# A change to a kernel

A Trainium2 kernel in raw Bass. Each change is traced through the code before it is run; then its result is given, and at the end why.

## The inputs

From the reference program:

~~~python
kernel_name = 'mk_gps_d2_gnn_r8_3b41a7'
~~~

The reference program's inputs, by name, type and shape:

~~~text
x: float32 [1250, 512]
src: int32 [20000]
dst: int32 [20000]
L0_gnn_W_self: float32 [512, 512]
L0_gnn_W_neigh: float32 [512, 512]
L0_gnn_bias: float32 [512]
L0_gnn_gamma: float32 [512]
L0_gnn_beta: float32 [512]
L0_mix_W_v: float32 [512, 512]
L0_mix_W_theta: float32 [512, 512]
L0_ffn_Wq: float32 [512, 1024]
L0_ffn_bq: float32 [1024]
L0_ffn_keys: float32 [8, 2, 256, 64]
L0_ffn_w_down: float32 [65536, 512]
L0_ffn_w_up: float32 [65536, 512]
L1_gnn_W_qkv: float32 [1536, 512]
L1_gnn_b_qkv: float32 [1536]
L1_gnn_W_ff: float32 [512, 512]
L1_gnn_b_ff: float32 [512]
L1_mix_w_qkv: float32 [1536, 512]
L1_mix_w_out: float32 [512, 512]
L1_mix_b_out: float32 [512]
L1_ffn_gw1: float32 [512, 256]
L1_ffn_gb1: float32 [256]
L1_ffn_gw2: float32 [256, 8]
L1_ffn_gb2: float32 [8]
L1_ffn_we1: float32 [8, 512, 1024]
L1_ffn_be1: float32 [8, 1024]
L1_ffn_we2: float32 [8, 1024, 512]
L1_ffn_be2: float32 [8, 512]
~~~

## The kernel

This version passes the check below. Parts that the changes do not touch are left out, as marked.

~~~python
from contextlib import ExitStack
import concourse.bass as bass
from concourse import mybir
F32 = mybir.dt.float32
F32R = mybir.dt.float32r
BF16 = mybir.dt.bfloat16
F16 = mybir.dt.float16
I32 = mybir.dt.int32
U32 = mybir.dt.uint32
U16 = mybir.dt.uint16
ALU = mybir.AluOpType
ACT = mybir.ActivationFunctionType
AX = mybir.AxisListType.X
P = 128
N = 1250
NT = -(-N // P)
NP = NT * P
TAIL = N - (NT - 1) * P
D = 512
KC = D // P
E = 20000
EPAIR = 250
EC = EPAIR // 2
NG = E // EPAIR
HEADS = 8
NKEYS = 256
TOPK = 8
EXP = 8
HID = 1024
HC = HID // P
SPLIT = 4
EPS = 1e-5
NEG = -1e30
CHUNKS = [(0, 512), (512, 512), (1024, 256)]
class Core:
    def __init__(self, nc, ctx, ins, out):
        self.nc, self.ctx, self.ins, self.out = nc, ctx, ins, out
        self.x = ctx.enter_context(nc.sbuf_tensor("x_rows", [P, NT, D], F32))
        self.xnT = ctx.enter_context(nc.sbuf_tensor("xnT", [P, KC, NP], F32))
        self.ident = ctx.enter_context(nc.sbuf_tensor("ident", [P, P], F32))
        self.shares = nc.dram_tensor("edge_shares", (NT, P, NT, P), F32, kind="Internal").ap()
        self.qk_parts = nc.dram_tensor("qk_parts", (2 * HEADS, 2, D // HEADS, NP), F32, kind="Internal").ap()
        self.masks = nc.dram_tensor("edge_masks", (NT, P, NP), BF16, kind="Internal").ap()
        self.counts = nc.dram_tensor("edge_counts", (NT, P, NP), U16, kind="Internal").ap()
# ... lines 45 to 56 left out
class RowStats:
    def __init__(self, c, st, tag):
        sb = lambda n, s: st.enter_context(c.nc.sbuf_tensor(tag + n, s, F32))
# ... lines 60 to 62 left out
    def moments(self, dve, part):
# ... lines 64 to 70 left out
        dve.tensor_scalar(self.rstd[:, lo:hi], self.mv[:, lo:hi, 1], EPS, None, ALU.add).then_inc(self.s_mv, 1)
# ... lines 72 to 81 left out
def wait_alone(c, eng, sem, value):
    eng.wait_ge(sem, value)
    if c.passed is None:
        c.stage += 1
        c.passed = c.sem(f"passed{c.stage}")
    eng.sem_inc(c.passed, 1)
def column(t):
    return bass.ds(t * P, P)
def stage_prepare(c, keep, ahead):
    nc, ins = c.nc, c.ins
    neigh, kv = keep
    ws, keys, bias, gamma = ahead
    with ExitStack() as st:
        sb = lambda n, s, d=F32: st.enter_context(nc.sbuf_tensor(n, s, d))
        ps = lambda n, s: st.enter_context(nc.psum_tensor(n, s, F32))
        wv, wth, wn = sb("wv", [P, KC, D]), sb("wth", [P, KC, D]), sb("wn", [P, KC, D])
        rows, beta = sb("rows", [P, 2, D]), sb("beta", [P, D])
        norm = RowStats(c, st, "p_")
        gram, m1 = sb("gram", [P, KC, D]), sb("m1", [P, KC, D])
        xsum, xbar, ones = sb("xsum", [P, KC]), sb("xbar", [P, KC, P]), sb("ones", [P, P])
        edge_i, edge_f = sb("edge_i", [NG, 2, EPAIR], I32), sb("edge_f", [NG, 2, EPAIR])
        ends = sb("ends", [NG, 2])
        edges = sb("edges", [EC, 4, 2 * NG])
        shifted = sb("shifted", [EC, 2, 2 * NG])
        row = sb("row", [1, 6, NT * NG], F16)
        group_i, group_id = sb("group_i", [1, NG], I32), sb("group_id", [1, NG])
        tile_i, tile_lo, tile_hi = sb("tile_i", [P, NT], I32), sb("tile_lo", [P, NT]), sb("tile_hi", [P, NT])
# ... lines 109 to 123 stand in the diff
            sp.dma_start(edge_i[:, 0, :], ins["src"].rearrange("(g e) -> g e", g=NG)).then_inc(s["edges_in"], 16)
            sp.dma_start(edge_i[:, 1, :], ins["dst"].rearrange("(g e) -> g e", g=NG)).then_inc(s["edges_in"], 16)
            for name, lo, hi in (("x0", 0, SPLIT), ("x", SPLIT, NT - 1)):
                sp.dma_start(c.x[:, lo:hi, :], ins["x"][lo * P:hi * P, :].rearrange("(t p) d -> p t d", p=P)).then_inc(s[name], 16)
            sp.wait_ge(s["tail"], 1)
            sp.dma_start(c.x[0:TAIL, NT - 1, :], ins["x"][(NT - 1) * P:N, :]).then_inc(s["x"], 16)
            for w, name in ((wv, "W_vT"), (wth, "W_thetaT"), (wn, "W_neighT")):
                sp.dma_start(w[:, :, :], ins[name].rearrange("(k p) n -> p k n", p=P)).then_inc(s["w"], 16)
            sp.dma_start(beta[:, :], ins["beta"].partition_broadcast(P)).then_inc(s["w"], 16)
            sp.dma_start(ws[:, :, :], ins["W_selfT"].rearrange("(k p) n -> p k n", p=P)).then_inc(s["ahead"], 16)
            for dst, name in ((bias, "bias"), (gamma, "gamma")):
# ... lines 135 to 148 stand in the diff
        def _(pool):
            pool.memset(c.x[96:P, NT - 1, :], 0.0).then_inc(s["tail"], 1)
            pool.wait_ge(s["tail"], 1)
            pool.memset(c.ident[:, :], 0.0).then_inc(s["id0"], 1)
            pool.wait_ge(s["id0"], 1)
            pool.affine_select(out=c.ident[:, :], in_=c.ident[:, :], compare_op=ALU.not_equal, fill=1.0,
                               base=0, pattern=[[-1, P]], channel_multiplier=1).then_inc(s["id"], 1)
            pool.memset(ones[:, :], 1.0).then_inc(s["ones"], 1)
            pool.memset(zero[:, :], 0.0).then_inc(s["zero"], 1)
            pool.iota(group_i[:, :], pattern=[[1, NG]], base=0, channel_multiplier=0).then_inc(s["const"], 1)
            pool.iota(tile_i[:, :], pattern=[[P, NT]], base=0, channel_multiplier=0).then_inc(s["const"], 1)
            pool.iota(node_i[:, :], pattern=[[1, NP]], base=0, channel_multiplier=0).then_inc(s["const"], 1)
            pool.wait_ge(s["const"], 3)
# ... lines 162 to 174 stand in the diff
            dve.tensor_copy(edge_f[:, :, :], edge_i[:, :, :]).then_inc(s["edge_f"], 1)
            dve.drain()
            dve.tensor_reduce(ends[:, 0:1], edge_f[:, 1, :], AX, ALU.min)
            dve.tensor_reduce(ends[:, 1:2], edge_f[:, 1, :], AX, ALU.max).then_inc(s["ends"], 1)
            dve.wait_ge(s["edge_tr"], 1)
            dve.memset(edges[:, :, NG:2 * NG], -2.0 * NP)
            dve.tensor_copy(edges[:, :, 0:NG], psT[0:EC, 0, 0:4 * NG].rearrange("p (a g) -> p a g", a=4)).then_inc(s["edges"], 1)
            r = [row[0:1, i, :].rearrange("p (t g) -> p t g", t=NT) for i in range(6)]
            lowest = row[0:1, 4, 0:NG].unsqueeze(1).to_broadcast([1, NT, NG])
            highest = row[0:1, 5, 0:NG].unsqueeze(1).to_broadcast([1, NT, NG])
            gid = group_id[0:1, :].unsqueeze(1).to_broadcast([1, NT, NG])
            dve.tensor_copy(row[0:1, 4, 0:NG], psT[0:1, 1, 0:NG])
            dve.tensor_copy(row[0:1, 5, 0:NG], psT[0:1, 1, NG:2 * NG]).then_inc(s["edges"], 1)
            dve.wait_ge(s["x0"], 16)
            norm.moments(dve, 0)
            for b in range(2):
                norm.normalise(dve, b, rows[:, b, :]).then_inc(s["rows"], 1)
            dve.wait_ge(s["x"], 32)
            norm.moments(dve, 1)
            with dve.Fori(1, NT // 2) as j:
                for b in range(2):
                    dve.wait_ge(s["gram"], j * 2 + b)
                    norm.normalise(dve, j * 2 + b, rows[:, b, :]).then_inc(s["rows"], 1)
# ... lines 198 to 203 left out
            dve.tensor_tensor(r[2], r[0], r[1], ALU.mult)
            dve.drain()
            dve.scalar_tensor_tensor(out=r[0], in0=r[2], scalar=-1000.0, in1=gid, op0=ALU.mult, op1=ALU.add)
            dve.scalar_tensor_tensor(out=r[1], in0=gid, scalar=1.0, in1=r[2], op0=ALU.add, op1=ALU.mult)
# ... lines 208 to 211 left out
            dve.tensor_scalar(bounds_f[:, 2, :], bounds_f[:, 0, :], 0.0, 1000.0, ALU.is_lt, ALU.mult)
            dve.drain()
            dve.tensor_tensor(bounds_f[:, 0, :], bounds_f[:, 0, :], bounds_f[:, 2, :], ALU.add)
# ... lines 215 to 217 left out
            dve.tensor_scalar(many_u[:, :], bounds_f[:, 3, :], 1.0, 1.0, ALU.max, ALU.add)
            dve.drain()
            dve.tensor_scalar(bounds[:, NT:2 * NT], many_u[:, :], 1, None, ALU.logical_shift_right)
            dve.tensor_copy(bounds[:, 0:NT], bounds_f[:, 0, :]).then_inc(s["bounds"], 1)
            dve.wait_ge(s["tdone"], NT)
            dve.tensor_reduce(xsum[:, :], c.xnT[:, :, :], AX, ALU.add)
            dve.wait_ge(s["ones"], 1)
            dve.drain()
# ... lines 226 to 267 stand in the diff
            with act.Fori(0, NT // 2) as j:
                for b in range(2):
# ... lines 270 to 282 stand in the diff
                    n = min(4, NT - 4 * g)
                    act.wait_ge(s["turned"], t * 3 + (g + 1))
                    act.activation(shareT[:, 4 * g:4 * g + n, :], psT[:, g % 2, 0:n * P].rearrange("p (a n) -> p a n", a=n),
                                   ACT.Copy).then_inc(s["turned_out"], 1)
# ... lines 287 to 298 stand in the diff
            with act.Fori(1, NT // 2) as j:
                for b in range(2):
                    counts(j * 2 + b, b)
                    turned(j * 2 + (b - 2))
                    shares(j * 2 + (b - 1), 1 - b)
            turned(NT - 2)
            shares(NT - 1, 1)
            turned(NT - 1)
            for t in range(NT):
                act.wait_ge(s["near"], t + 1)
                act.activation(neigh[:, t, :], psB[:, t % 2, :], ACT.Copy).then_inc(s["nout"], 1)
            act.wait_ge(s["nout"], NT)
        @block.tensor
        def _(pe):
            pe.wait_ge(s["id"], 1)
            pe.wait_ge(s["edge_f"], 1)
            for a in range(4):
                pe.transpose(psT[0:EC, 0, a * NG:(a + 1) * NG], edge_f[:, a // 2, a % 2 * EC:(a % 2 + 1) * EC],
                             c.ident[0:NG, 0:NG])
            pe.wait_ge(s["ends"], 1)
            for a in range(2):
                mm = pe.matmul(psT[0:1, 1, a * NG:(a + 1) * NG], ends[:, a:a + 1], c.ident[0:NG, 0:NG], start=True, stop=True)
            mm.then_inc(s["edge_tr"], 1)
            pe.wait_ge(s["edges"], 2)
            pe.sem_inc(s["gram"], 1)
            def tile(t, b, first):
                pe.wait_ge(s["rows"], t + 1)
                if not first:
                    pe.wait_ge(s["tdone"], t - 1)
                for k in range(KC):
# ... lines 329 to 335 stand in the diff
                tile(b, b, True)
            with pe.Fori(1, NT // 2) as j:
# ... lines 338 to 378 stand in the diff
                pe.wait_ge(s["share"], t + 1)
                for g in range(3):
                    pe.wait_ge(s["turned_out"], t * 3 + (g - 1) if g else t * 3)
                    for a in range(4 * g, min(4 * g + 4, NT)):
                        mm = pe.transpose(psT[:, g % 2, a % 4 * P:(a % 4 + 1) * P], share[:, a * P:(a + 1) * P], c.ident[:, :])
                    mm.then_inc(s["turned"], 1)
            count(0, 0)
            count(1, 1)
            with pe.Fori(1, NT // 2) as j:
                for b in range(2):
                    count(j * 2 + b, b)
# ... lines 390 to 401 stand in the diff
                for k in range(KC):
                    mm = pe.matmul(psB[:, t % 2, :], c.xnT[:, k, t * P:(t + 1) * P], wn[:, k, :], start=k == 0, stop=k == KC - 1)
                mm.then_inc(s["near"], 1)
# ... lines 405 to 411 stand in the diff
    ws, keys, bias, gamma = ahead
    with ExitStack() as st:
        sb = lambda n, s, d=F32: st.enter_context(nc.sbuf_tensor("m_" + n, s, d))
        ps = lambda n, s: st.enter_context(nc.psum_tensor("m_" + n, s, F32))
        ring = sb("ring", [P, RING, 2 * D])
        wq, bq = sb("wq", [P, KC, HEADS * P]), sb("bq", [P, HEADS])
        share, h_sum = sb("share", [P, NT, P]), sb("h_sum", [P, D])
# ... lines 419 to 429 left out
        rows_at = sb("rows_at", [P, HEADS, TOPK], U32)
        lowest, expo, total = sb("lowest", [P, HEADS]), sb("expo", [P, HEADS, TOPK]), sb("total", [P, HEADS])
        inner, part, rtotal = sb("inner", [P, 2, TOPK]), sb("part", [P, 2, TOPK]), sb("rtotal", [P, 2])
        psT, psQ, psS, acc, psH = ps("psT", [P, D]), ps("psQ", [P, 2, D]), ps("psS", [P, 2, D]), ps("acc", [P, D]), ps("psH", [P, 2, D])
        names = ("w", "number0", "number", "share_in", "layer", "moments", "root", "x1", "moments1", "root1",
                 "coming", "tr", "xT", "q", "qT", "score", "scored", "best", "found", "soft", "inner", "diag", "slot_free", "x2")
        s = {n: c.sem("m_" + n) for n in names}
        s_land = [c.sem(f"m_landed{i}") for i in range(RING)]
# ... lines 438 to 440 left out
        def _(sp):
            sp.dma_start(share[:, :, :], c.shares[0].rearrange("p a n -> p a n")).then_inc(s["share_in"], 16)
            sp.dma_start(wq[:, :, :], ins["Wq"].rearrange("(k p) n -> p k n", p=P)).then_inc(s["w"], 16)
            sp.dma_start(bq[:, :], ins["bqT"]).then_inc(s["w"], 16)
            for t in range(1, NT):
                sp.wait_ge(s["layer"], t)
                sp.dma_start(share[:, :, :], c.shares[t].rearrange("p a n -> p a n")).then_inc(s["share_in"], 16)
        @block.gpsimd
        def _(pool):
            pool.iota(number_i[:, :], pattern=[[1, TOPK]], base=0, channel_multiplier=0).then_inc(s["number0"], 1)
# ... lines 451 to 457 stand in the diff
                    for k in range(TOPK):
                        nth = (t * HEADS + h) * TOPK + k
# ... lines 460 to 467 stand in the diff
                for i in range(2):
                    dve.max(top[:, i, b, :], psS[:, i, NKEYS * b:NKEYS * (b + 1)])
            dve.drain()
            for b in range(2):
                for i in range(2):
                    find = dve.max_index(top_at[:, i, b, :], top[:, i, b, :], psS[:, i, NKEYS * b:NKEYS * (b + 1)])
            find.then_inc(s["scored"], 1)
        def choose(dve, q):
            h = q % STEPS * 2
            dve.tensor_tensor(pairs[:, :, :, :], top[:, 0, :, :].unsqueeze(3).to_broadcast([P, 2, TOPK, TOPK]),
                              top[:, 1, :, :].unsqueeze(2).to_broadcast([P, 2, TOPK, TOPK]), ALU.add)
# ... lines 479 to 483 left out
            dve.tensor_scalar(lowest[:, h:h + 2], best[:, h:h + 2, 0], -1.0, None, ALU.mult).then_inc(s["best"], 1)
# ... lines 485 to 500 left out
            dve.scalar_tensor_tensor(out=rows_at[:, h:h + 2, :], in0=chosen[:, 0:2, :], scalar=float(NKEYS), in1=chosen[:, 2:4, :],
                                     op0=ALU.mult, op1=ALU.add).then_inc(s["found"], 1)
# ... lines 503 to 508 left out
        def use(dve, t, h):
            b = h % 2
            for k in range(TOPK):
                nth = (t * HEADS + h) * TOPK + k
                slot = nth % RING
# ... lines 514 to 582 left out
        def _(act):
# ... lines 584 to 589 left out
            def soften(q):
                act.wait_ge(s["best"], q + 1)
                for h in range(q % STEPS * 2, q % STEPS * 2 + 2):
                    act.activation(expo[:, h, :], best[:, h, :], ACT.Exp, bias=lowest[:, h:h + 1],
                                   accum_out=total[:, h:h + 1]).then_inc(s["soft"], 1)
# ... lines 595 to 603 left out
            def diagonals(t, h):
                for k in range(TOPK):
                    act.wait_ge(s["inner"], (t * HEADS + h) * TOPK + k + 1)
                    act.activation(diag[:, h % 2 * TOPK + k, :], c.ident[:, :], ACT.Relu,
                                   scale=inner[:, h % 2, k:k + 1]).then_inc(s["diag"], 1)
# ... lines 609 to 713 left out
        sb = lambda n, s: st.enter_context(c.nc.sbuf_tensor(n, s, F32))
# ... lines 715 to 720 left out
PAIRS = HEADS // 2
def chunked(w):
    return w.rearrange("(k p) n -> p k n", p=P)
def transposed_norm(c, tag, ahead):
    nc = c.nc
    with ExitStack() as st:
        norm = RowStats(c, st, tag)
        rows = st.enter_context(nc.sbuf_tensor(tag + "rows", [P, 2, D], F32))
        psT = st.enter_context(nc.psum_tensor(tag + "psT", [P, 2, D], F32))
# ... lines 730 to 765 left out
def stage_token_mix(c, mix, weights, ahead):
    nc, ins = c.nc, c.ins
    with ExitStack() as st:
        sb = lambda n, s, d=F32: st.enter_context(nc.sbuf_tensor("t_" + n, s, d))
        ps = lambda n, s: st.enter_context(nc.psum_tensor("t_" + n, s, F32))
        wqk, wv, wo = weights
        q, k_rows = sb("q", [P, NT, D]), sb("k_rows", [P, NT, P])
        kT = sb("kT", [P, 2, NP])
        low, ksum, rk = sb("low", [P, PAIRS]), sb("ksum", [P, PAIRS]), sb("rk", [P, PAIRS])
# ... lines 775 to 864 left out
                dve.tensor_scalar(low[:, m:m + 1], low[:, m:m + 1], -1.0, None, ALU.mult).then_inc(s["low"], 1)
# ... lines 866 to 877 left out
        def _(act):
# ... lines 879 to 881 left out
            def exponent(m):
# ... lines 883 to 885 left out
                act.activation(kT[:, m % 2, 0:N], psK[:, 0:N], ACT.Exp, bias=low[:, m:m + 1],
                               accum_out=ksum[:, m:m + 1]).then_inc(s["kexp"], 1)
# ... lines 888 to 907 left out
def stage_projections(c, v, w, join_loads):
    nc, ins = c.nc, c.ins
    with ExitStack() as st:
        sb = lambda n, s, d=F32: st.enter_context(nc.sbuf_tensor("p3_" + n, s, d))
        ps = lambda n, s: st.enter_context(nc.psum_tensor("p3_" + n, s, F32))
        bqk, bq8, bv = sb("bqk", [P, 2 * PAIRS]), sb("bq8", [P, PAIRS]), sb("bv", [P, D])
        full, parts = sb("full", [P, 2, NP]), sb("parts", [P, 2, 2, NP], F32R)
        psP, psV = ps("psP", [P, 2, 3, D]), ps("psV", [P, 2, D])
        s = {n: c.sem("p3_" + n) for n in ("ahead", "b", "bq8", "made", "full", "split", "kept_0", "kept_1", "v", "vout")}
        block = st.enter_context(nc.Block())
        @block.sync
        def _(sp):
            sp.dma_start(bqk[:, :], ins["b_qkT"]).then_inc(s["b"], 16)
            sp.dma_start(bv[:, :], ins["b_v"].partition_broadcast(P)).then_inc(s["b"], 16)
            for dst, src in join_loads:
                sp.dma_start(dst, src).then_inc(s["ahead"], 16)
# ... lines 924 to 929 left out
            for b in range(2):
                sp.wait_ge(s[f"kept_{b}"], 64 * PAIRS)
            sp.wait_ge(s["ahead"], 16 * len(join_loads))
        @block.tensor
        def _(pe):
            for i in range(2 * PAIRS):
# ... lines 936 to 947 left out
                mm.then_inc(s["v"], 1)
        @block.scalar
        def _(act):
            act.wait_ge(s["bq8"], 1)
            for i in range(2 * PAIRS):
# ... lines 953 to 965 stand in the diff
                if i >= 2:
                    dve.wait_ge(s[f"kept_{b}"], 64 * (i // 2))
                dve.tensor_copy(parts[:, b, 0, :], full[:, b, :])
                dve.drain()
                dve.tensor_tensor(parts[:, b, 1, :], full[:, b, :], parts[:, b, 0, :], ALU.subtract).then_inc(s["split"], 1)
            for t in range(NT):
                dve.wait_ge(s["v"], t + 1)
                dve.tensor_tensor(v[:, t, :], psV[:, t % 2, :], bv[:, :], ALU.add).then_inc(s["vout"], 1)
def stage_edge_attention(c, v, msg):
    nc = c.nc
    with ExitStack() as st:
        sb = lambda n, s, d=F32: st.enter_context(nc.sbuf_tensor("a_" + n, s, d))
        ps = lambda n, s: st.enter_context(nc.psum_tensor("a_" + n, s, F32))
        cnt, mask = sb("cnt", [P, 2, NP], U16), sb("mask", [P, 2, NP], BF16)
        q, k = sb("q", [P, 4, P], F32R), sb("k", [P, 2, 2, 2, NP], F32R)
        prob, pT = sb("prob", [P, 2, NP]), sb("pT", [P, 2, NT, P])
        low, den, rden = sb("low", [P, 2]), sb("den", [P, 4]), sb("rden", [P, 4])
        junk = sb("junk", [P, N], BF16)
        psS, psT = ps("psS", [P, 2, 3 * D]), ps("psT", [P, 2, D])
        names = ("score", "low", "exp", "weighed", "turned", "pT", "sums", "msg", "rden", "pad",
                 "mask0", "mask1", "cnt0", "cnt1", "q0", "q1", "q2", "q3", "k0", "k1")
        s = {n: c.sem("a_" + n) for n in names}
        U, GROUP = 2 * NT, 4
# ... lines 989 to 993 left out
        def _(sp):
# ... lines 995 to 1002 left out
            def load_group(m, j):
                g = m * J + j
                for b in range(2):
                    tile = bass.ds(j * 2 + b, 1)
                    sp.wait_ge(s["low"], g * GROUP + (2 * b + 2))
                    sp.dma_start(mask[:, b, :], c.masks[tile, :, :].rearrange("a p n -> p (a n)")).then_inc(s[f"mask{b}"], 16)
                    sp.wait_ge(s["weighed"], g * GROUP + (2 * b + 2))
                    sp.dma_start(cnt[:, b, :], c.counts[tile, :, :].rearrange("a p n -> p (a n)")).then_inc(s[f"cnt{b}"], 16)
# ... lines 1011 to 1028 left out
        def _(pe):
            pe.sem_inc(s["score"], 4)
            pe.sem_inc(s["turned"], 6)
# ... lines 1032 to 1041 left out
            def turn(n, h, piece):
# ... lines 1043 to 1053 left out
                mm.then_inc(s["turned"], 1)
# ... lines 1055 to 1081 left out
            for m in range(PAIRS):
                with pe.Fori(0, J - 1) as j:
                    group(m, j, m)
                group(m, J - 1, m + 1 if m + 1 < PAIRS else None)
        @block.vector
        def _(dve):
            dve.sem_inc(s["weighed"], 4)
            dve.sem_inc(s["low"], 4)
            dve.wait_ge(s["pad"], 1)
            def lowest(g, i):
                n, b, h = g * GROUP + i, i // 2, i % 2
# ... lines 1093 to 1099 stand in the diff
                                         op0=ALU.is_lt, op1=ALU.mult).then_inc(s["low"], 1)
            def weigh(g, i):
                n, b, h = g * GROUP + i, i // 2, i % 2
                if h == 0:
                    dve.wait_ge(s[f"cnt{b}"], g * 16 + 16)
                dve.wait_ge(s["exp"], n + 3)
                dve.scalar_tensor_tensor(out=prob[:, h, 0:N], in0=prob[:, h, 0:N], scalar=1.0, in1=cnt[:, b, 0:N],
                                         op0=ALU.min, op1=ALU.mult, accum_out=den[:, i:i + 1]).then_inc(s["weighed"], 1)
# ... lines 1108 to 1115 left out
            with dve.Fori(0, GROUPS - 1) as g:
# ... lines 1117 to 1121 left out
                    lowest(GROUPS - 1, i + 1)
                weigh(GROUPS - 1, i)
        @block.scalar
        def _(act):
            act.sem_inc(s["msg"], 4)
            act.sem_inc(s["exp"], 2)
# ... lines 1128 to 1134 stand in the diff
                act.wait_ge(s["sums"], n + 1)
                act.activation(pT[:, h, a:z, :], psT[:, bank, 0:(z - a) * P].rearrange("p (a n) -> p a n", n=P),
                               ACT.Copy).then_inc(s["pT"], 1)
            def message(g, i):
                n, at, h = g * GROUP + i, g * 2 + i // 2, i % 2
                if h == 0:
                    act.wait_ge(s["rden"], at + 1)
                wait_alone(c, act, s["sums"], n + 3)
                act.activation(msg[:, bass.ds(at, 1), 64 * h:64 * h + 64].rearrange("p a n -> p (a n)"),
                               psT[:, 0, 2 * P + 64 * h:2 * P + 64 * h + 64], ACT.Copy, scale=rden[:, i:i + 1]).then_inc(s["msg"], 1)
# ... lines 1145 to 1163 left out
def stage_join(c, msg, mix, weights, ahead):
    nc = c.nc
    with ExitStack() as st:
        sb = lambda n, s, d=F32: st.enter_context(nc.sbuf_tensor("j_" + n, s, d))
        ps = lambda n, s: st.enter_context(nc.psum_tensor("j_" + n, s, F32))
        wff, bff, bout = weights
        mT, y, rows = sb("mT", [P, 2, KC, P]), sb("y", [P, 2, D]), sb("rows", [P, 2, D])
        stats, mv, var, root, rstd = sb("stats", [P, NT, 6]), sb("mv", [P, NT, 2]), sb("var", [P, NT]), sb("root", [P, NT]), sb("rstd", [P, NT])
        psT, psO, psN = ps("psT", [P, 2, D]), ps("psO", [P, 2, D]), ps("psN", [P, 2, D])
        s = {n: c.sem("j_" + n) for n in ("turned", "mT", "out", "sum_out", "var", "root", "rows", "norm_turned", "norm_out",
# ... lines 1174 to 1176 left out
        def _(sp):
            for dst, src in ahead:
                sp.dma_start(dst, src).then_inc(s["ahead"], 16)
# ... lines 1180 to 1254 left out
def stage_attention(c, ahead):
    ins = c.ins
    with ExitStack() as st:
        sb = lambda n, s: st.enter_context(c.nc.sbuf_tensor(n, s, F32))
# ... lines 1259 to 1282 left out
def stage_gate(c, route, weights, ahead):
    nc, ins = c.nc, c.ins
    share, slot_of, slots, first_block, block_count = route
    with ExitStack() as st:
        sb = lambda n, s, d=F32: st.enter_context(nc.sbuf_tensor("r_" + n, s, d))
        ps = lambda n, s: st.enter_context(nc.psum_tensor("r_" + n, s, F32))
# ... lines 1289 to 1292 left out
        at, expert_i, expert = sb("at", [P, NT, 8]), sb("expert_i", [P, EXP], I32), sb("expert", [P, EXP])
        gap, second, first, hit = sb("gap", [P, NT]), sb("second", [P, NT]), sb("first", [P, NT]), sb("hit", [P, 2, NT, EXP])
        part, comb = sb("part", [P, 2, NT, EXP]), sb("comb", [P, NT, EXP])
        member, below, ones = sb("member", [P, NT, EXP]), sb("below", [P, P]), sb("ones", [P, P])
        rank, tally, before = sb("rank", [P, NT, EXP]), sb("tally", [P, NT, EXP]), sb("before", [P, NT + 1, EXP])
# ... lines 1298 to 1303 left out
        psG, psL, psC, psB = ps("psG", [P, 2, D]), ps("psL", [P, 3, NT, EXP]), ps("psC", [EXP, 3, D]), ps("psB", [P, 2, D])
# ... lines 1305 to 1397 left out
            dve.tensor_tensor(logit[:, :, :], logit[:, :, :], wide(peak[:, :]), ALU.subtract).then_inc(s["shifted"], 1)
# ... lines 1399 to 1425 left out
            dve.tensor_tensor(member[:, :, :], hit[:, 0, :, :], hit[:, 1, :, :], ALU.add).then_inc(s["both"], 1)
# ... lines 1427 to 1463 left out
            dve.tensor_copy(slot_of[:, :, :], slot_f[:, :, :]).then_inc(s["slot"], 1)
# ... lines 1465 to 1467 left out
def stage_expert_layers(c, route, weights):
    nc, ins = c.nc, c.ins
    share, slot_of, slots, first_block, block_count = route
    with ExitStack() as st:
        sb = lambda n, s, d=F32: st.enter_context(nc.sbuf_tensor("e_" + n, s, d))
        ps = lambda n, s: st.enter_context(nc.psum_tensor("e_" + n, s, F32))
        w1, w2, be1 = weights
        at, rows, rowsT = sb("at", [P, 1], U32), sb("rows", [P, D]), sb("rowsT", [P, KC, P])
        hT, y = sb("hT", [P, HC, P]), sb("y", [P, D])
        psT, psU, psY = ps("psT", [P, D]), ps("psU", [P, HC, P]), ps("psY", [P, D])
# ... lines 1478 to 1486 left out
        def _(sp):
# ... lines 1488 to 1492 left out
            with sp.Fori(1, EXP // 2) as i:
                for b in range(2):
                    done = first_of(sp, i * 2 + (b - 1))
# ... lines 1496 to 1502 left out
                pool.tensor_copy(at[:, :], slots[:, bass.ds(n, 1)]).then_inc(s["at"], 1)
# ... lines 1504 to 1508 left out
            pool.tensor_copy(at[:, :], slots[:, 0:1]).then_inc(s["at"], 1)
# ... lines 1510 to 1519 left out
        def _(pe):
# ... lines 1521 to 1526 left out
            with pe.Fori(0, EXP // 2) as i:
                for b in range(2):
                    first, many = first_of(pe, i * 2 + b), count_of(pe, i * 2 + b)
# ... lines 1530 to 1548 left out
        def _(act):
            with act.Fori(0, EXP) as e:
                first, many = first_of(act, e), count_of(act, e)
                with act.Fori(0, many) as j:
                    n = first + j
                    wait_alone(c, act, s["down"], n)
                    for m in range(HC):
                        if m % (HC // 2) == 0:
                            wait_alone(c, act, s["hidden" if m else "up"], n + 1)
                        act.activation(hT[:, m, :], psU[:, m, :], ACT.Gelu,
                                       bias=be1[:, bass.ds(e * HC + m, 1)]).then_inc(s["gelu"], 1)
# ... lines 1560 to 1574 left out
def stage_combine(c, route):
    nc = c.nc
    share, slot_of, slots, first_block, block_count = route
# ... lines 1578 to 1608 left out
def gate_weights(c, st):
    ins = c.ins
    sb = lambda n, s: st.enter_context(c.nc.sbuf_tensor("x_" + n, s, F32))
# ... lines 1612 to 1615 left out
def stage_experts(c, gate):
    ins = c.ins
    with ExitStack() as st:
        sb = lambda n, s, d: st.enter_context(c.nc.sbuf_tensor("x_" + n, s, d))
        route = (sb("share", [P, CHOICES, NT], F32), sb("slot_of", [P, CHOICES, NT], U32), sb("slots", [P, BLOCKS + 1], U32),
                 sb("first_block", [P, EXP + 1], I32), sb("block_count", [P, EXP], I32))
# ... lines 1622 to 1658 left out
def kernel(**inputs):
# ... lines 1660 to 1663 left out
    ins = {name: nc.dram_tensor("in_" + name, a.shape, mybir.dt.from_np(a.dtype), kind="ExternalInput").ap()
# ... lines 1665 to 1668 left out
~~~

## The check

Each version is built for the chip and then run in the instruction-level simulator with its race detector on. The run must end, and the outputs must be finite and agree with the reference within bounds. A version can fail by a data race, a semaphore race, a deadlock, NaN or inf, wrong values, a read of memory that it has not written, or a refusal by the build. The simulator fills memory that was never written with NaN and refuses most reads of bytes that still belong to an earlier tile. The race detector takes semaphore waits and drains, with what follows from them, as order. Queue order serves between TensorE's matmuls and transposes, except in the row-tile case below; on another engine it does not order a compute instruction's write after an earlier compute instruction's read, whatever the distance. It also counts as data races, when nothing orders them, two engines on one PSUM bank and 32-partition quadrant, reads included; two matmuls from different row tiles of one tiling mode into one bank and quadrant; and two Pool instructions in which different Q7 cores both read or both write the same 16 partitions, the cores being counted from each operand's start partition. A wait on an engine's compute instruction covers its earlier compute instructions. Most reads of SBUF or PSUM bytes last written under another tensor's name are refused, padding included.

## Change 1, to the kernel above

~~~diff
--- before.py
+++ after.py
@@ -109,15 +109,17 @@
         bounds_f, bounds, many_u = sb("bounds_f", [1, 5, NT]), sb("bounds", [1, 2 * NT], U32), sb("many", [1, NT], U32)
         node_i, node_id = sb("node_i", [P, NP], I32), sb("node_id", [P, NP], F16)
         zero = sb("zero", [P, D], BF16)
-        hot_dst, hot_src = sb("hot_dst", [EC, 4, P], BF16), sb("hot_src", [EC, 4, NP], BF16)
-        cnt, cnt16, mask, share, shareT = sb("cnt", [P, 2, NP]), sb("cnt16", [P, NP], U16), sb("mask", [P, NP], BF16), sb("share", [P, NP]), sb("shareT", [P, NT, P])
-        deg, rdeg = sb("deg", [P, 2]), sb("rdeg", [P, 2])
+        hot_dst, hot_src = sb("hot_dst", [EC, 2, 4, P], BF16), sb("hot_src", [EC, 2, 4, NP], BF16)
+        cnt16, mask, share, shareT = sb("cnt16", [P, 2, NP], U16), sb("mask", [P, 2, NP], BF16), sb("share", [P, NP]), sb("shareT", [P, NT, P])
+        deg, rdeg, unlinked = sb("deg", [P, 2]), sb("rdeg", [P, 2]), sb("unlinked", [P, 1])
         psB, psT = ps("psB", [P, 6, D]), ps("psT", [P, 2, D])
         names = ("tail", "x0", "x", "edges_in", "w", "ahead", "id0", "id", "ones", "zero", "const", "edge_f", "ends", "edge_tr",
-                 "edges", "bounds", "rows", "tr", "tdone", "gram", "gdone", "gout", "bar", "mm", "ev", "mean", "near", "nout",
-                 "hot", "hot_free", "cnt", "cnt_out", "cnt16", "deg", "share", "turned", "turned_out", "stored", "kept")
+                 "edges", "bounds", "rows", "tr", "tdone", "gram", "gout", "flip", "flipped", "bar", "sum", "mm", "ev", "mean", "near", "nout",
+                 "hot0", "hot1", "hot_free0", "hot_free1", "cnt", "cnt_out", "masked", "deg", "share", "turned", "turned_out",
+                 "stored0", "stored1", "kept", "unlinked")
         s = {n: c.sem("p_" + n) for n in names}
         block = st.enter_context(nc.Block())
+        FLIP = {1: psT[:, 0, 0:P], 2: psT[:, 0, P:3 * P], 3: psT[:, 1, 0:3 * P]}
         C2 = [psB[:, 3 * b:3 * b + 3, :].rearrange("p a n -> p (a n)") for b in range(2)]
         @block.sync
         def _(sp):
@@ -135,14 +137,17 @@
                 sp.dma_start(dst[:, :], ins[name].partition_broadcast(P)).then_inc(s["ahead"], 16)
             for i in range(2):
                 sp.dma_start(keys[64 * i:64 * i + 64, :, :], ins["keysT"][i]).then_inc(s["ahead"], 16)
-            with sp.Fori(0, NT) as t:
-                sp.wait_ge(s["cnt16"], t * 2 + 1)
-                sp.dma_start(c.counts[bass.ds(t, 1), :, :].rearrange("a p n -> p (a n)"), cnt16[:, :]).then_inc(s["stored"], 16)
-                sp.wait_ge(s["cnt16"], t * 2 + 2)
-                sp.dma_start(c.masks[bass.ds(t, 1), :, :].rearrange("a p n -> p (a n)"), mask[:, :]).then_inc(s["stored"], 16)
-                wait_alone(c, sp, s["turned_out"], t * 3 + 3)
-                sp.dma_start(c.shares[bass.ds(t, 1), :, :, :].rearrange("u p a n -> p (u a) n"), shareT[:, :, :]).then_inc(s["kept"], 16)
-            sp.wait_ge(s["stored"], 32 * NT)
+            with sp.Fori(0, NT // 2) as j:
+                for b in range(2):
+                    t = j * 2 + b
+                    sp.wait_ge(s["cnt_out"], j * 2 + (b + 1))
+                    sp.dma_start(c.counts[bass.ds(t, 1), :, :].rearrange("a p n -> p (a n)"), cnt16[:, b, :]).then_inc(s[f"stored{b}"], 16)
+                    sp.wait_ge(s["masked"], j * 2 + (b + 1))
+                    sp.dma_start(c.masks[bass.ds(t, 1), :, :].rearrange("a p n -> p (a n)"), mask[:, b, :]).then_inc(s[f"stored{b}"], 16)
+                    wait_alone(c, sp, s["turned_out"], j * 6 + (3 * b + 3))
+                    sp.dma_start(c.shares[bass.ds(t, 1), :, :, :].rearrange("u p a n -> p (u a) n"), shareT[:, :, :]).then_inc(s["kept"], 16)
+            for b in range(2):
+                sp.wait_ge(s[f"stored{b}"], 16 * NT)
             sp.wait_ge(s["kept"], 16 * NT)
             sp.wait_ge(s["ahead"], 80)
         @block.gpsimd
@@ -162,13 +167,7 @@
             pool.tensor_copy(group_id[:, :], group_i[:, :]).then_inc(s["const"], 1)
             pool.tensor_copy(tile_lo[:, :], tile_i[:, :]).then_inc(s["const"], 1)
             pool.tensor_copy(node_id[:, :], node_i[:, :]).then_inc(s["const"], 1)
-            with pool.Fori(0, NT // 2) as j:
-                for b in range(2):
-                    t = j * 2 + b
-                    pool.wait_ge(s["cnt_out"], t + 1)
-                    wait_alone(c, pool, s["stored"], t * 32)
-                    pool.tensor_copy(cnt16[:, :], cnt[:, b, :]).then_inc(s["cnt16"], 1)
-                    pool.tensor_scalar(mask[:, :], cnt[:, b, :], 0.0, NEG, ALU.is_equal, ALU.mult).then_inc(s["cnt16"], 1)
+            pool.memset(unlinked[:, :], -NEG).then_inc(s["unlinked"], 1)
         @block.vector
         def _(dve):
             dve.wait_ge(s["edges_in"], 32)
@@ -226,42 +225,43 @@
             for k in range(KC):
                 bar = dve.tensor_scalar(xbar[:, k, :], ones[:, :], xsum[:, k:k + 1], 1.0 / N, ALU.mult, ALU.mult)
             bar.then_inc(s["bar"], 1)
+            dve.wait_ge(s["w"], 64)
+            dve.wait_ge(s["sum"], 1)
+            dve.tensor_tensor(beta[:, :], beta[:, :], psT[:, 1, :], ALU.add).then_inc(s["mean"], 1)
+            dve.drain()
+            dve.tensor_tensor(c.x[:, :, :], c.x[:, :, :], beta[:, :].unsqueeze(1).to_broadcast([P, NT, D]), ALU.add)
             dve.wait_ge(s["bounds"], 1)
-            done = dve.alloc_register("groups_done")
-            dve.reg_mov(done, 0)
-            def one_hots(t):
+            done = [dve.alloc_register(f"groups_done{b}") for b in range(2)]
+            for b in range(2):
+                dve.reg_mov(done[b], 0)
+            def one_hots(t, b):
                 first = dve.value_load(bounds[0:1, bass.ds(t, 1)], min_val=0, max_val=NG - 1)
                 many = dve.value_load(bounds[0:1, bass.ds(t + NT, 1)], min_val=1, max_val=NG // 2)
-                before = dve.snap(done)
+                before = dve.snap(done[b])
                 dve.drain()
                 dve.tensor_scalar(shifted[:, :, :], edges[:, 2:4, :], tile_lo[0:EC, bass.ds(t, 1)], None, ALU.subtract)
                 dve.drain()
                 with dve.Fori(0, many) as i:
                     for j in range(4):
                         at = bass.ds(first + i * 2 + j // 2, 1)
-                        dve.wait_ge(s["hot_free"], (before + i) * 4 + (j + 1))
-                        dve.tensor_scalar(hot_dst[:, j, :], node_id[0:EC, 0:P], shifted[:, j % 2, at], None, ALU.is_equal)
-                        dve.tensor_scalar(hot_src[:, j, :], node_id[0:EC, :], edges[:, j % 2, at], None,
-                                          ALU.is_equal).then_inc(s["hot"], 1)
-                dve.reg_add(done, done, many)
+                        dve.wait_ge(s[f"hot_free{b}"], (before + i) * 4 + (j + 1))
+                        dve.tensor_scalar(hot_dst[:, b, j, :], node_id[0:EC, 0:P], shifted[:, j % 2, at], None, ALU.is_equal)
+                        dve.tensor_scalar(hot_src[:, b, j, :], node_id[0:EC, :], edges[:, j % 2, at], None,
+                                          ALU.is_equal).then_inc(s[f"hot{b}"], 1)
+                dve.reg_add(done[b], done[b], many)
             def degrees(t, b):
                 dve.wait_ge(s["cnt_out"], t + 1)
                 dve.tensor_scalar(rdeg[:, b:b + 1], deg[:, b:b + 1], 1.0, None, ALU.max)
                 dve.drain()
                 dve.reciprocal(rdeg[:, b:b + 1], rdeg[:, b:b + 1]).then_inc(s["deg"], 1)
-            one_hots(0)
-            one_hots(1)
+            one_hots(0, 0)
+            one_hots(1, 1)
             degrees(0, 0)
             with dve.Fori(1, NT // 2) as k:
                 for b in range(2):
-                    one_hots(k * 2 + b)
+                    one_hots(k * 2 + b, b)
                     degrees(k * 2 + (b - 1), 1 - b)
             degrees(NT - 1, 1)
-            dve.wait_ge(s["mm"], 2 * KC + 1)
-            dve.wait_ge(s["w"], 64)
-            dve.tensor_tensor(beta[:, :], beta[:, :], psT[:, 1, :], ALU.add).then_inc(s["mean"], 1)
-            dve.drain()
-            dve.tensor_tensor(c.x[:, :, :], c.x[:, :, :], beta[:, :].unsqueeze(1).to_broadcast([P, NT, D]), ALU.add)
         @block.scalar
         def _(act):
             norm.roots(act)
@@ -270,13 +270,17 @@
                     wait_alone(c, act, s["tr"], j * 2 + (b + 1))
                     act.activation(c.xnT[:, :, column(j * 2 + b)], psT[:, b, :].rearrange("p (k n) -> p k n", k=KC),
                                    ACT.Copy).then_inc(s["tdone"], 1)
-            act.wait_ge(s["gdone"], 1)
+            act.wait_ge(s["gram"], NT + 1)
             for m in range(KC):
-                act.activation(gram[:, m, :], psB[:, m, :], ACT.Copy).then_inc(s["gout"], 1)
-            for m in range(2 * KC):
-                act.wait_ge(s["mm"], m + 1)
-                dst, scale = (m1, 1.0) if m < KC else (kv, 1.0 / (N * D ** 0.5))
-                act.activation(dst[:, m % KC, :], psB[:, 4 + m % 2, :], ACT.Copy, scale=scale).then_inc(s["ev"], 1)
+                act.activation(gram[:, m, m * P:D], psB[:, m, m * P:D], ACT.Copy).then_inc(s["gout"], 1)
+            for n in (3, 2, 1):
+                act.wait_ge(s["flip"], KC - n)
+                act.activation(gram[:, n, 0:n * P], FLIP[n], ACT.Copy).then_inc(s["flipped"], 1)
+            for i in range(2 * KC):
+                act.wait_ge(s["mm"], i + 1)
+                dst, m, scale = (m1, KC - 1 - i, 1.0) if i < KC else (kv, i - KC, 1.0 / (N * D ** 0.5))
+                act.activation(dst[:, m, :], psB[:, 4 + i % 2, :], ACT.Copy, scale=scale).then_inc(s["ev"], 1)
+            act.wait_ge(s["unlinked"], 1)
             def turned(t):
                 wait_alone(c, act, s["kept"], t * 16)
                 for g in range(3):
@@ -287,12 +291,14 @@
             def counts(t, b):
                 act.wait_ge(s["cnt"], t + 1)
                 if not isinstance(t, int):
-                    act.wait_ge(s["cnt16"], t * 2 - 2)
-                    act.wait_ge(s["share"], t - 1)
-                act.activation(cnt[:, b, :], C2[b][:, 0:NP], ACT.Copy, accum_out=deg[:, b:b + 1]).then_inc(s["cnt_out"], 1)
+                    act.wait_ge(s[f"stored{b}"], t * 16 - b * 16)
+                act.activation(cnt16[:, b, :], C2[b][:, 0:NP], ACT.Copy, accum_out=deg[:, b:b + 1]).then_inc(s["cnt_out"], 1)
+                act.activation(mask[:, b, :], C2[b][:, 0:NP], ACT.Relu, bias=unlinked[:, :], scale=NEG).then_inc(s["masked"], 1)
             def shares(t, b):
                 act.wait_ge(s["deg"], t + 1)
-                act.activation(share[:, :], cnt[:, b, :], ACT.Copy, scale=rdeg[:, b:b + 1]).then_inc(s["share"], 1)
+                if not isinstance(t, int) or t:
+                    act.wait_ge(s["turned"], t * 3)
+                act.activation(share[:, :], cnt16[:, b, :], ACT.Copy, scale=rdeg[:, b:b + 1]).then_inc(s["share"], 1)
             counts(0, 0)
             counts(1, 1)
             shares(0, 0)
@@ -329,7 +335,7 @@
                     mm = pe.transpose(psT[:, b, k * P:(k + 1) * P], rows[:, b, k * P:(k + 1) * P], c.ident[:, :])
                 mm.then_inc(s["tr"], 1)
                 for m in range(KC):
-                    mm = pe.matmul(psB[:, m, :], rows[:, b, m * P:(m + 1) * P], rows[:, b, :], start=first and b == 0,
+                    mm = pe.matmul(psB[:, m, m * P:D], rows[:, b, m * P:(m + 1) * P], rows[:, b, m * P:D], start=first and b == 0,
                                    stop=True, skip_group_check=True)
                 mm.then_inc(s["gram"], 1)
             for b in range(2):
@@ -338,41 +344,54 @@
                 for b in range(2):
                     tile(j * 2 + b, b, False)
             pe.wait_ge(s["w"], 64)
-            pe.matmul(psB[:, 4, 0:P], c.ident[:, :], c.ident[:, :], start=True, stop=True).then_inc(s["gdone"], 1)
-            for m in range(2 * KC):
-                left, right = (gram, wv) if m < KC else (wth, m1)
-                if m < KC:
-                    pe.wait_ge(s["gout"], KC)
-                if m >= 2:
-                    pe.wait_ge(s["ev"], m - 1)
-                if m == KC:
+            pe.wait_ge(s["tdone"], NT)
+            pe.wait_ge(s["gout"], KC)
+            for n in (3, 2, 1):
+                for m in range(n):
+                    mm = pe.transpose(FLIP[n][:, m * P:(m + 1) * P], gram[:, m, n * P:(n + 1) * P], c.ident[:, :])
+                mm.then_inc(s["flip"], 1)
+            for i in range(2 * KC):
+                left, right, m = (gram, wv, KC - 1 - i) if i < KC else (wth, m1, i - KC)
+                if 0 < i < KC:
+                    pe.wait_ge(s["flipped"], i)
+                if i >= 2:
+                    pe.wait_ge(s["ev"], i - 1)
+                if i == KC:
+                    pe.wait_ge(s["bar"], 1)
+                    pe.wait_ge(s["flipped"], 3)
+                    for k in range(KC):
+                        mm = pe.matmul(psT[:, 1, :], xbar[:, k, :], wv[:, k, :], start=k == 0, stop=k == KC - 1)
+                    mm.then_inc(s["sum"], 1)
                     pe.wait_ge(s["ev"], KC)
                 for k in range(KC):
-                    mm = pe.matmul(psB[:, 4 + m % 2, :], left[:, k, m % KC * P:(m % KC + 1) * P], right[:, k, :],
+                    mm = pe.matmul(psB[:, 4 + i % 2, :], left[:, k, m * P:(m + 1) * P], right[:, k, :],
                                    start=k == 0, stop=k == KC - 1)
                 mm.then_inc(s["mm"], 1)
-            pe.wait_ge(s["ev"], 2 * KC)
-            pe.wait_ge(s["tdone"], NT)
             pe.wait_ge(s["zero"], 1)
-            pe.sem_inc(s["hot_free"], 4)
+            for b in range(2):
+                pe.sem_inc(s[f"hot_free{b}"], 4)
             pe.wait_ge(s["bounds"], 1)
-            done = pe.alloc_register("groups_done")
-            pe.reg_mov(done, 0)
+            pe.wait_ge(s["mean"], 1)
+            done = [pe.alloc_register(f"groups_done{b}") for b in range(2)]
+            for b in range(2):
+                pe.reg_mov(done[b], 0)
             def count(t, b):
                 many = pe.value_load(bounds[0:1, bass.ds(t + NT, 1)], min_val=1, max_val=NG // 2)
-                before = pe.snap(done)
+                before = pe.snap(done[b])
                 if not isinstance(t, int):
-                    pe.wait_ge(s["cnt_out"], t - 1)
+                    pe.wait_ge(s["masked"], t - 1)
+                elif b:
+                    pe.wait_ge(s["ev"], 2 * KC)
                 for a, n in CHUNKS:
                     pe.matmul(C2[b][:, a:a + n], zero[:, 0:P], zero[:, 0:n], start=True, stop=True, skip_group_check=True)
                 with pe.Fori(0, many) as i:
                     for j in range(4):
-                        pe.wait_ge(s["hot"], (before + i) * 4 + (j + 1))
+                        pe.wait_ge(s[f"hot{b}"], (before + i) * 4 + (j + 1))
                         for a, n in CHUNKS:
-                            mm = pe.matmul(C2[b][:, a:a + n], hot_dst[:, j, :], hot_src[:, j, a:a + n], start=False,
+                            mm = pe.matmul(C2[b][:, a:a + n], hot_dst[:, b, j, :], hot_src[:, b, j, a:a + n], start=False,
                                            stop=True, skip_group_check=True)
-                        mm.then_inc(s["hot_free"], 1)
-                pe.reg_add(done, done, many)
+                        mm.then_inc(s[f"hot_free{b}"], 1)
+                pe.reg_add(done[b], done[b], many)
                 pe.matmul(C2[b][:, 0:P], zero[:, 0:P], zero[:, 0:P], start=False, stop=True,
                           skip_group_check=True).then_inc(s["cnt"], 1)
             def turn(t):
@@ -390,12 +409,7 @@
                     turn(j * 2 + (b - 2))
             turn(NT - 2)
             turn(NT - 1)
-            pe.wait_ge(s["cnt_out"], NT)
-            pe.wait_ge(s["turned_out"], 3 * NT)
-            pe.wait_ge(s["bar"], 1)
-            for k in range(KC):
-                mm = pe.matmul(psT[:, 1, :], xbar[:, k, :], wv[:, k, :], start=k == 0, stop=k == KC - 1)
-            mm.then_inc(s["mm"], 1)
+            pe.wait_ge(s["masked"], NT)
             for t in range(NT):
                 if t >= 2:
                     pe.wait_ge(s["nout"], t - 1)
@@ -405,7 +419,6 @@
 RING = 16
 STEPS = HEADS // 2
 PRODUCTS = 2 * KC + NT
-LAST_ROWS = 112
 def stage_layer0(c, keep, ahead):
     nc, ins = c.nc, c.ins
     neigh, kv = keep
@@ -451,7 +464,6 @@
             pool.wait_ge(s["number0"], 1)
             pool.tensor_copy(number[:, :], number_i[:, :]).then_inc(s["number"], 1)
             for t in range(NT):
-                n = P if t < NT - 1 else LAST_ROWS
                 for h in range(HEADS):
                     if h % 2 == 0:
                         pool.wait_ge(s["found"], t * STEPS + h // 2 + 1)
@@ -460,8 +472,8 @@
                         slot = nth % RING
                         if nth >= RING:
                             pool.wait_ge(s["slot_free"], nth - RING + 1)
-                        pool.indirect_dma_start(ring[0:n, slot, :], None, ins["table"],
-                                                bass.IndirectOffsetOnAxis(rows_at[0:n, h, k:k + 1], 0)).then_inc(s_land[slot], 16)
+                        pool.indirect_dma_start(ring[:, slot, :], None, ins["table"],
+                                                bass.IndirectOffsetOnAxis(rows_at[:, h, k:k + 1], 0)).then_inc(s_land[slot], 16)
         def tops(dve, q):
             dve.wait_ge(s["score"], 2 * q + 2)
             for b in range(2):
@@ -953,13 +965,13 @@
                 act.wait_ge(s["made"], i + 1)
                 if i >= 2:
                     act.wait_ge(s["split"], i - 1)
-                bias, scale = (bq8[:, i:i + 1], 64 ** -0.5) if i < PAIRS else (bqk[:, i:i + 1], 1.0)
+                bias, scale = (bq8[:, i:i + 1], -64 ** -0.5) if i < PAIRS else (bqk[:, i:i + 1], 1.0)
                 act.activation(full[:, i % 2, :], psP[:, i % 2, :, :].rearrange("p a n -> p (a n)")[:, 0:NP], ACT.Identity,
                                bias=bias, scale=scale).then_inc(s["full"], 1)
         @block.vector
         def _(dve):
             dve.wait_ge(s["b"], 32)
-            dve.tensor_scalar(bq8[:, :], bqk[:, 0:PAIRS], 64 ** -0.5, None, ALU.mult).then_inc(s["bq8"], 1)
+            dve.tensor_scalar(bq8[:, :], bqk[:, 0:PAIRS], -64 ** -0.5, None, ALU.mult).then_inc(s["bq8"], 1)
             for i in range(2 * PAIRS):
                 b = i % 2
                 dve.wait_ge(s["full"], i + 1)
@@ -1093,7 +1105,7 @@
                 if h == 0:
                     wait_alone(c, dve, s[f"mask{b}"], g * 16 + 16)
                 wait_alone(c, dve, s["score"], n + 5)
-                dve.tensor_tensor_reduce(junk[:, :], psS[:, h, 0:N], mask[:, b, 0:N], -1.0, 3e38, ALU.add, ALU.min,
+                dve.tensor_tensor_reduce(junk[:, :], psS[:, h, 0:N], mask[:, b, 0:N], 1.0, 3e38, ALU.add, ALU.min,
                                          low[:, h:h + 1])
                 dve.drain()
                 dve.scalar_tensor_tensor(out=low[:, h:h + 1], in0=low[:, h:h + 1], scalar=-0.1 * NEG, in1=low[:, h:h + 1],
@@ -1128,7 +1140,7 @@
             def exponent(n, h):
                 act.wait_ge(s["turned"], n * 3 + 3)
                 act.wait_ge(s["low"], n + 5)
-                act.activation(prob[:, h, 0:N], psS[:, h, 0:N], ACT.Exp, bias=low[:, h:h + 1]).then_inc(s["exp"], 1)
+                act.activation(prob[:, h, 0:N], psS[:, h, 0:N], ACT.Exp, bias=low[:, h:h + 1], scale=-1.0).then_inc(s["exp"], 1)
             def keep_turned(n, h, piece):
                 bank, a, z = PIECES[piece]
                 act.wait_ge(s["turned"], n * 3 + (7 + piece))
~~~

### Trace

**Step 1. Hunks in order.**
- Tiles: `hot_dst`/`hot_src` gain a parity dimension. `cnt` goes, `cnt16` and `mask` become two-deep, `unlinked` is new. Semaphores split per parity, and `flip`, `flipped`, `sum`, `masked` are new. `FLIP` views lie over `psT`.
- SP: stores run by pairs of tiles, waiting on `cnt_out`, `masked`, `turned_out`.
- Pool: the conversion loop goes and a memset of `unlinked` arrives.
- DVE: the beta and `c.x` additions move ahead of the one-hots, and the one-hot counters are per parity.
- ACT: upper-triangle `gram` copies, flips, products in a new order, `counts` writing U16 and BF16, and new waits in `shares`.
- PE: upper-triangle gram, transposes into `FLIP`, the `sum` matmuls moved, and `count` by parity.
- Layer 0: the gather covers all 128 rows.
- Projections and attention: q is negated, the mask is +1e30, and Exp takes scale -1.

**Step 2. Space and operands.** Per partition, `hot_src` grows 10240 bytes, `hot_dst` 1024, `cnt16` 2560 and `mask` 2560. `cnt` gives back 10240 and `unlinked` adds 4, so growth is about 6 KiB. The total cannot be formed from the printed lines. PSUM is `psB` with 6 banks and `psT` with 2, 8 in all. ACT reads PSUM and writes U16 or BF16 in SBUF, which is no narrow PSUM write. Nothing here is plainly refused.

**Step 3. Upper-triangle gram.** PE writes `psB[:, m, m * P:D]`. ACT waits `gram` at NT + 1 = 11, which is one `sem_inc` plus ten tiles, so all the matmuls are done. ACT then copies exactly the columns `m * P:D`. PE waits `gout` at 4 before transposing. The lower blocks needed are (1,0), (2,0), (2,1), (3,0), (3,1) and (3,2). `FLIP[n]` block m is the transpose of `gram[:, m, n*P:(n+1)*P]`, which is G[n block, m block]. The values are right.

**Step 4. Products.** i=0 takes m=3, whose column 3P:4P is stored for every k. i=1 takes m=2 and needs row block 3, `flipped` 1. i=2 takes m=1 and needs `flipped` 2. i=3 takes m=0 and needs `flipped` 3. The waits `flipped >= i` match. The outputs alternate banks 4 and 5 under `ev >= i - 1`. This closes.

**Step 5. Do the flips share a bank across engines?** One `psT` row is 512 fp32 = 2 KiB, one bank. `FLIP[3]` is in `psT` bank 1. `FLIP[2]` is `psT[:, 0, P:3 * P]` and `FLIP[1]` is `psT[:, 0, 0:P]`, both in `psT` bank 0. The PE schedule runs as follows:
- n=3: three transposes into bank 1, `flip` = 1.
- n=2: two transposes into bank 0, `flip` = 2.
- n=1: one transpose into bank 0, `flip` = 3.

No PE wait stands between these groups. ACT for n=2 waits `flip >= KC - n` = 2 and then reads `FLIP[2]` in bank 0. The n=1 transpose may be writing columns 0:P of that bank at the same time.

Could another line order the two? ACT would need `flip` 3 before the read, or PE would need `flipped` 2 before the n=1 transpose. PE first waits on `flipped` in the product loop, after all the transposes, and ACT waits for 3 only at n=1. All four quadrants are touched on both sides. The Trainium skill's PSUM page says that TensorE writing while ScalarE reads one bank and quadrant collides even at disjoint columns. This pair is unordered, hence a bank race.

**Step 6. `sum` and `mean`.** PE waits `bar` and `flipped` 3 before writing `psT` bank 1, so ACT's reads there are over. DVE waits `sum` 1, reads the bank and raises `mean`. PE waits `mean` before `count` and the later turns. `bar` comes from DVE before its `sum` wait, so no cycle forms. A drain stands before the `c.x` add, and `beta` is covered by `w` at 64.

**Step 7. One-hots.** `hot_free{b}` begins at 4. For parity b, group i and slot j, DVE waits for `(before + i) * 4 + j + 1`. The first round passes on the seed, and later rounds need the prior matmul on that slot. PE waits for the same number on `hot{b}`. The counters `done[b]` advance on both engines by the same `many`. This closes.

**Step 8. PSUM of the counts.** `count(0,0)` writes banks 0–2, copied out before `gout` 4. `count(1,1)` writes banks 3–5 and waits `ev` 8. For t=2, `masked >= 1` covers both ACT reads of tile 0, since a wait on an instruction covers its earlier ones. This closes.

**Step 9. Reuse of `cnt16` on ACT.** The removed `share >= t - 1` wait guarded the read of the count buffer by `shares(t-2)`. ACT now issues `shares(0,0)`, reading `cnt16[:, 0, :]`, and then `counts(2,0)`, writing it.
- `cnt >= 3` comes from PE `count(2)`, which precedes `turn(0)` on PE and needs only `masked` 1.
- `stored0 >= 32` is tile 0's two stores, both triggered by `cnt_out` and `masked`.

Neither waits for `share` 1. The write of `cnt16[:, 0, :]` is therefore not ordered after that read, and ACT queue order does not serve for a write after a read. This is a second race. `deg` is safe, because `shares(0,0)` waited for `deg` 1.

**Step 10. SP stores.** For t=2 in parity 0, `t * 16 - b * 16` = 32. For t=3 in parity 1 it is 48 - 16 = 32. Each parity receives two stores per tile, 32 for its first tile. The end is 5 tiles × 32 = 160 = 16·NT. This closes.

**Step 11. `share` buffer.** `shares(t)` waits `turned >= 3t`, so PE has finished all turns of tile t-1. This closes.

**Step 12. Signs.** Relu(-1e30·count + 1e30) gives 1e30 for zero and 0 for any positive count. Scores are -q·k + mask, the minimum is minus the greatest real score, and Exp uses -1 times the score plus that low. The 1e29 threshold still tells an all-masked row. The signs agree.

**Step 13. Gather.** Rows 96–127 of the last `c.x` tile are zeroed before 98 rows arrive. Padding rows therefore carry defined indices, as rows 98–111 already did. The full 128 rows name written data.

**Step 14. Weighing.** No cycle and no value fault appears. The `FLIP` bank conflict comes first, in stage prepare, and rests on absent ordering rather than on timing. The `cnt16` overwrite is the second race. The forecast is a data race, reported at the ACT read of `FLIP[2]` against the PE transpose into `FLIP[1]`.

Verdict before the run: it fails with a data race (chance of passing: 5 in 100).

### Result

The version failed with a data race.

~~~text
PsumBankConflict: PSUM bank conflict (core 0): Activation READ(psT) and the earlier PE WRITE(psT) both use PSUM bank 6, partitions 0-31, and nothing orders them: the earlier instruction is PE instruction #92 and engine Activation is only synchronized with PE instructions through #91.
Prior Instruction I-939 :  PE Matmult out=[dt.float32@psT_set:[[1024, 128], [1, 128]]] in=[dt.float32@ident_set:[[128, 128], [1, 128]], dt.float32@gram_set+128:[[2048, 128], [1, 128]]] start_tensor_calc=True stop_tensor_calc=True is_transpose=True tile_size=(128, 128) tile_position=(0, 0)  update:S[p_flip]++1
Current Instruction I-722 : ACT Activation wait:S[p_flip]>=2 out=[dt.float32@gram_set+1024:[[2048, 128], [1, 256]]] in=[dt.float32@psT_set+128:[[1024, 128], [1, 256]], 0, 1, 0] func=ActivationFunctionType.Copy  update:S[p_flipped]++1
~~~

## Trying a fix

Step 5 found it: I-722 waits for `p_flip` >= 2, covering PE through #91, while I-939 is PE #92, the `FLIP[1]` transpose in bank 6. ACT must wait for count 3 before reading `FLIP[2]`. Step 9's `cnt16` overwrite needs its `share` wait back.

~~~diff
--- before.py
+++ after.py
@@ -275,5 +275,5 @@
                 act.activation(gram[:, m, m * P:D], psB[:, m, m * P:D], ACT.Copy).then_inc(s["gout"], 1)
             for n in (3, 2, 1):
-                act.wait_ge(s["flip"], KC - n)
+                act.wait_ge(s["flip"], 1 if n == 3 else 3)
                 act.activation(gram[:, n, 0:n * P], FLIP[n], ACT.Copy).then_inc(s["flipped"], 1)
             for i in range(2 * KC):
@@ -293,4 +293,5 @@
                 if not isinstance(t, int):
                     act.wait_ge(s[f"stored{b}"], t * 16 - b * 16)
+                    act.wait_ge(s["share"], t - 1)
                 act.activation(cnt16[:, b, :], C2[b][:, 0:NP], ACT.Copy, accum_out=deg[:, b:b + 1]).then_inc(s["cnt_out"], 1)
                 act.activation(mask[:, b, :], C2[b][:, 0:NP], ACT.Relu, bias=unlinked[:, :], scale=NEG).then_inc(s["masked"], 1)
~~~

PE raises `flip` to 3 without waiting on `flipped`, so ACT's later wait closes no cycle and orders both bank 6 reads. `shares(t-2)` already stands before `counts(t)`, so `share` reaches t - 1. That wait also orders the next `rdeg` write through `cnt_out`. No space is added. The remaining risk is a fault hidden behind the first, in left-out lines or the later stages. Chance of passing: 84 in 100.

The patched version passed the check.

The run confirms that the build accepts the patched version and that it passes the race detector and the value bounds; it was not run on a chip. The patch cures the bank conflict. ACT gives up copying `FLIP[2]` while PE makes the `FLIP[1]` transpose. The restored `share` wait was not tested alone. The forecast's "also orders the next `rdeg` write" adds nothing: the `cnt_out` wait already covered ACT's earlier `shares` read.

## Why change 1 failed

The rule comes from the PSUM page of the Trainium skill and the check: PE and ACT must not use one bank and 32-partition quadrant at once, whatever the columns. Before the change no transposes into `FLIP` stood here, because the whole `gram` was copied after `gdone`. For `cnt16` the rule is the check's: ACT's queue does not order a write after an earlier read; `act.wait_ge(s["share"], t - 1)` had guarded the old `cnt`.

On a chip the fault shows if the two bank accesses overlap: the page measures `PSUM_COLLISION`, with status 1004 and mostly wrong read data. No version here was run on a chip.

The trace in hindsight. Step 5 decided the first failure, and step 14 named the very pair in the message. The recounted numbers agree: `gram` 11, growth 6148 bytes, store waits 32, final store total 160. Step 9's clause that `count(2)` "needs only `masked` 1" is too narrow: it also waits for `hot0`, raised by `one_hots(2, 0)`, which does not wait for `share` either. Its second race still follows from the printed waits, at t=2 and at later tiles too, but no run showed it: the first run stopped at the bank conflict, and the patched version mends both at once. Step 2 could not form the space total from the printed lines; the results show that the build went through.

To carry over. When a change packs several PE results into PSUM and another engine copies each as it is signalled, check by bank and quadrant that no later PE write shares both with a copy still allowed to run. When a buffer takes over another's readers, check that the wait guarding its overwrite came along.
